# A change to a kernel

A Trainium2 kernel in raw Bass. Each change is traced through the code before it is run; then its result is given, and at the end why.

## The inputs

From the reference program:

~~~python
kernel_name = 'mk_recurrent_d2_jaxref_r8_69b37c'
~~~

The reference program's inputs, by name, type and shape:

~~~text
L0_attn_x: float32 [8, 512, 128]
L0_attn_Wq: float32 [128, 128]
L0_attn_bq: float32 [128]
L0_attn_Wk: float32 [128, 128]
L0_attn_bk: float32 [128]
L0_attn_Wv: float32 [128, 128]
L0_attn_bv: float32 [128]
L0_ffn_gate: float32 [128, 8]
L0_ffn_W1: float32 [8, 128, 256]
L0_ffn_b1: float32 [8, 256]
L0_ffn_W2: float32 [8, 256, 128]
L0_ffn_b2: float32 [8, 128]
L1_attn_norm_w: float32 [128]
L1_attn_in_proj_w: float32 [512, 128]
L1_attn_conv_w: float32 [256, 4]
L1_attn_conv_b: float32 [256]
L1_attn_x_proj_w: float32 [40, 256]
L1_attn_dt_proj_w: float32 [256, 8]
L1_attn_dt_proj_b: float32 [256]
L1_attn_A_log: float32 [256, 16]
L1_attn_D: float32 [256]
L1_attn_out_proj_w: float32 [128, 256]
L1_ffn_centroids: float32 [8, 128]
L1_ffn_gamma: float32 [8, 128]
L1_ffn_beta: float32 [8, 128]
L1_ffn_W1: float32 [8, 512, 128]
L1_ffn_b1: float32 [8, 512]
L1_ffn_W2: float32 [8, 128, 512]
L1_ffn_b2: float32 [8, 128]
~~~

## The kernel

This version passes the check below. Parts that the changes do not touch are left out, as marked.

~~~python
from contextlib import ExitStack
import numpy as np
import concourse.bass as bass
from concourse import mybir
F32 = mybir.dt.float32
BF16 = mybir.dt.bfloat16
I32, U32 = mybir.dt.int32, mybir.dt.uint32
ALU = mybir.AluOpType
ACT = mybir.ActivationFunctionType
AX = mybir.AxisListType
NB, T, D = 8, 512, 128
NT = T // 128
E = 8
H0, H1 = 256, 512
NCH = E * H0 // 128
ST = (T - E) // 128 + E
NG = -(-ST // 4)
HC = H1 // 128
DI, NS, TAPS, RANK = 256, 16, 4, 8
NH = DI // 128
STEPS = NS * NH
EPS = 1e-5
PAIRED = 1 + (NB - 3) // 2 * 2
PER = NCH // E
BANKS = 4
DECAYS = 4
STATES = 4
def chunk_steps():
    out = []
    for c in range(NCH + PER):
        if c < NCH:
            out.append(("h", c))
# ... lines 33 to 54 left out
def at(group, start, end, steps):
    return [(start + (end - start) * k / len(steps), group, s) for k, s in enumerate(steps)]
def each(name, n):
    return [(name, i) for i in range(n)]
PLACES = (
    at("C", 0.0000, 0.0040, [("xr", 0)]) + at("C", 0.0350, 0.0390, [("y", 0)]) + at("C", 0.0700, 0.0740, [("op", 0)])
    + at("A", 0.0000, 0.0100, [("xin", 0)]) + at("A", 0.0300, 0.0400, [("ln0", 0)]) + at("A", 0.0600, 0.0700, [("xT", 0)])
    + at("A", 0.0700, 0.1100, [("gl", 0), ("q", 0), ("k", 0), ("v", 0)])
    + at("A", 0.0889, 0.1016, [("gate", 0)]) + at("A", 0.1147, 0.1894, each("s", NT)) + at("A", 0.1530, 0.1580, [("gT", 0)])
    + at("A", 0.1953, 0.1993, [("b2", 0)]) + at("A", 0.1980, 0.2480, each("p", NT)) + at("A", 0.2783, 0.2883, [("o", 0)])
# ... lines 65 to 71 stand in the diff
    + at("H", 0.8983, 0.9083, [("fetch", 0)])
    + [(0.0, "F", ("w", 0))] + at("F", 0.0150, 0.8000, tile_steps())
    + [(max(0.0, (NH * n - 1.5) / STEPS), "F", ("c", n)) for n in range(NS)]
    + at("F", 0.8600, 0.9142, each("get", NT)) + at("F", 0.9676, 0.9716, [("ft", 0)]) + at("F", 0.9850, 0.9890, [("silu", 0)]))
PLACES.sort(key=lambda x: x[0])
# ... lines 77 to 83 stand in the diff
    return "".join(g for g in "AHFC" if 0 <= it + AHEAD[g] < NB)
def slots(groups):
    return [[(g, s) for t, g, s in PLACES if g in groups and int(t * STEPS) == k] for k in range(STEPS)]
JOBS = {g: [s for gg, s in ORDER if gg == g and (g, s[0]) not in NO_BANK] for g in "AHFC"}
BANK = {}
for _g, _s in ORDER:
    if (_g, _s[0]) not in NO_BANK:
        BANK[_g, _s] = len(BANK) % BANKS
IN_BANK = {g: [[s for s in JOBS[g] if BANK[g, s] == k] for k in range(BANKS)] for g in "AHFC"}
LINKS = {("dve", "A"): 32, ("dve", "H"): 48, ("pool", "A"): 2, ("pool", "H"): 8}
class Batch:
    def __init__(self, eng, reg, plus, products=None):
        self.eng, self.reg, self.plus = eng, reg, plus
        self.products = {1: reg} if products is None else products
    def __add__(self, n):
        return Batch(self.eng, self.reg, self.plus + n, self.products)
    def of(self, k, more=0):
        if self.reg is None:
            return self.plus * k + more
        if k not in self.products:
            self.products[k] = self.eng.snap(self.reg * k)
        return self.products[k] + (self.plus * k + more)
# ... lines 106 to 115 left out
def build(nc, ins, out, xs_dram, ys_dram, kept_dram):
    nc.disable_value_cache = True
    ctx = ExitStack()
    with ctx:
        def sb(name, shape, dt=F32):
            return ctx.enter_context(nc.sbuf_tensor(name, shape, dt))
        def sem(name):
            return ctx.enter_context(nc.semaphore(name))
# ... lines 124 to 126 left out
        W = {"b1r": hs[0:96, 0], "b2r": hs[0:96, 1, 0:D], "before": hs[:, 1, D:D + 128]}
# ... lines 128 to 137 left out
        Aneg = sb("Aneg", [128, NH * NS])
# ... lines 139 to 143 left out
        x_in = sb("x_in", [128, NT, D])
        x_tok = sb("x_tok", [128, NT, D])
        xr = sb("xr", [128, NT, D])
        ot = sb("ot", [128, NT, D])
        stats = sb("stats", [128, NT, 6])
        mv = sb("mv", [128, NT, 2])
# ... lines 150 to 156 stand in the diff
        hT = qkv[:, 1]
        ab, rl = qkv[:, 0:NH], qkv[:, NH:2 * NH]
        nmax = sb("nmax", [128, NT])
        rsum = sb("rsum", [128, NT])
# ... lines 161 to 170 stand in the diff
        gp = sb("gp", [128, NT, E])
        eq = sb("eq", [128, NT, E])
        oh1 = sb("oh1", [128, NT, E])
        oh2 = sb("oh2", [128, NT, E])
        gates = sb("gates", [128, NT, E])
# ... lines 176 to 188 stand in the diff
        dt8 = sb("dt8", [128, T])
        delta = sb("delta", [128, 2, NH, T])
        du = sb("du", [128, 2, NH, T])
        am = sb("am", [128, NT])
        alpha = sb("alpha", [128, 2, NT])
# ... lines 194 to 201 left out
        pos = sb("pos", [128, 2, NT], U32)
# ... lines 203 to 208 left out
        fe = sb("fe", [128, NT, D])
        g1 = ys[:, 0:4]
        diagD = sb("diagD", [128, 128])
        y1 = sb("y1", [128, T])
        dA = sb("dA", [128, DECAYS, T])
        st = sb("st", [128, STATES, T])
        Cs = sb("Cs", [128, 2, T])
        work = [ctx.enter_context(nc.psum_tensor(f"work{k}", [128, T], F32)) for k in range(BANKS)]
        b_row = [ctx.enter_context(nc.psum_tensor(f"b_row{k}", [128, T], F32)) for k in range(2)]
        dbu0 = ctx.enter_context(nc.psum_tensor("dbu0", [128, T], F32))
        yacc = ctx.enter_context(nc.psum_tensor("yacc", [128, T], F32))
        loads = {k: sem("load_" + k) for k in ("small", "ffn0", "mamba", "ffn1")}
        ready = {g: sem("ready" + g) for g in "AHFC"}
        free = {g: [sem(f"free{g}{k}") for k in range(BANKS)] for g in "AHFC"}
        chain = {k: sem("chain_%s_%s" % k) for k in LINKS}
# ... lines 224 to 232 stand in the diff
            return len(range(half, NG, 2))
        def weights_of(half):
            return len(range(half, ST, 2))
        def since(eng, semaphore, value):
            if not isinstance(value, int) or value > 0:
                eng.wait_ge(semaphore, value)
        def filled(eng, g, step, b):
            eng.wait_ge(ready[g], b.of(len(JOBS[g]), JOBS[g].index(step) + 1))
        def emptied(eng, g, step, b):
            k = BANK[g, step]
            eng.wait_ge(free[g][k], b.of(len(IN_BANK[g][k]), IN_BANK[g][k].index(step) + 1))
        def bank_free(eng, g, step, it, groups):
            k = BANK[g, step]
            def jobs_of(present):
                return [(gg, s) for gg, s in ORDER if gg in present and BANK.get((gg, s)) == k]
            run = jobs_of(groups)
            at = run.index((g, step))
            if at:
                gg, s = run[at - 1]
                emptied(eng, gg, s, it + AHEAD[gg])
            else:
                before = jobs_of(groups_of(it.plus - 1) if it.reg is None else "AHF")
# ... lines 255 to 265 stand in the diff
            return work[BANK[g, step]]
        def tiles(ap):
            return ap.rearrange("p (i d) -> p i d", i=NT)
        class Link:
            def __init__(self, eng, who, g, b):
                self.eng, self.key, self.b, self.n = eng, (who, g), b, 0
            def __call__(self, ins):
# ... lines 273 to 275 left out
                self.eng.wait_ge(chain[self.key], self.b.of(LINKS[self.key], self.n))
            def end(self):
                if self.n < LINKS[self.key]:
                    self.eng.sem_inc(chain[self.key], LINKS[self.key] - self.n)
        def run(eng, body, after_first=None, before_scan=None):
            const = Batch(eng, None, 0)
# ... lines 282 to 300 left out
        def _(sp):
            def load_x(b):
# ... lines 303 to 305 left out
                sp.dma_start(x_in[:], ins["x"][0][n].rearrange("(i p) d -> p i d", p=128)
                             ).then_inc(sig["x_in"], 16)
            def body(it, par, groups):
                for k in {1, 16, 16 * NG, 16 * NT, len(JOBS["F"])} | {len(x) for x in IN_BANK["F"]}:
                    it.of(k)
                for g, step in ORDER:
                    name, k = step
                    if g == "F" and g in groups:
                        b = it
                        tiles_k = min(4, ST - 4 * k)
                        if name == "w":
                            if k == 0:
                                sp.wait_ge(sig["pos"], b.of(1, 1))
                                if b.is_(0):
                                    sp.wait_ge(prep_dve, 4)
# ... lines 321 to 324 left out
                            sp.sem_inc(sig["sp_go"], 1)
                            e = sp.value_load(texp[0:1, par, k:k + 1], min_val=0, max_val=E - 1)
                            sp.dma_start(w1s[:, k % 2], W["w1f"][:, bass.ds(e * H1, H1)]).then_inc(w_ld[k % 2], 16)
                        elif name == "ld":
                            filled(sp, g, ("xs", k - 1), b)
                            sp.dma_start(xs_in[:, 0:tiles_k], xs_dram[4 * k:4 * k + tiles_k].rearrange("i p d -> p i d")
                                         ).then_inc(sig["xs_ld"], 16)
                        elif name == "st":
                            if k == 0:
                                since(sp, sig["got"], b.of(16 * NT))
                                sp.sem_inc(sig["sp_go"], 1)
# ... lines 336 to 340 left out
                    elif g == "A" and g in groups and name == "xin" and not it.is_(-2):
                        b = it + 2
                        sp.wait_ge(sig["x1"], b.of(1))
                        sp.sem_inc(sig["sp_go"], 1)
                        load_x(b)
                    elif g == "H" and g in groups and name == "fetch":
                        b = it + 1
                        if "F" in groups:
                            filled(sp, "F", ("xs", NG - 1), it)
                            sp.sem_inc(sig["sp_go"], 1)
                        sp.wait_ge(sig["put"], b.of(16 * NT, 16 * NT))
                        sp.dma_start(xs_in[:], xs_dram[0:4].rearrange("i p d -> p i d")).then_inc(sig["xs_ld"], 16)
                    elif g == "H" and g in groups and name == "keep":
                        b = it + 1
                        since(sp, sig["xr"], b.of(16, -16))
                        sp.sem_inc(sig["sp_go"], 1)
                        sp.wait_ge(sig["x1"], b.of(1, 1))
                        sp.dma_start(kept_dram[1 - par].rearrange("(i p) d -> p i d", p=128), x_tok[:]
                                     ).then_inc(sig["kept"], 16)
                    elif g == "C" and g in groups and name == "xr":
                        b = it + -1
                        since(sp, sig["ot"], b.of(1))
                        sp.sem_inc(sig["sp_go"], 1)
                        sp.wait_ge(sig["kept"], b.of(16, 16))
                        sp.dma_start(xr[:], kept_dram[1 - par].rearrange("(i p) d -> p i d", p=128)
                                     ).then_inc(sig["xr"], 16)
                    elif g == "C" and g in groups and name == "op":
                        b = it + -1
                        sp.wait_ge(sig["ot"], b.of(1, 1))
                        sp.dma_start(out[b.of(1)].rearrange("(i p) d -> p i d", p=128), ot[:]).then_inc(sig["out"], 16)
            load_x(Batch(sp, None, 0))
            for part, names in LOADS.items():
                for name in names:
                    sp.dma_start(W[name][96:96 + RANK] if name == "dtpT" else W[name][:], ins[name][0]).then_inc(loads[part], 16)
            sp.wait_ge(prep_dve, 1)
            for k in range(NG):
                n = min(4, ST - 4 * k)
                sp.dma_start(xs_dram[4 * k:4 * k + n].rearrange("i p d -> p i d"), fe[:, 0:n]).then_inc(sig["xs_zero"], 16)
            run(sp, body)
            sp.wait_ge(sig["out"], 16 * NB)
        @block.tensor
        def _(pe):
# ... lines 383 to 385 left out
            def a_step(g, step, it, par, groups):
# ... lines 387 to 432 left out
                elif name == "x1T":
                    pe.wait_ge(sig["xn1"], b.of(1, 1))
                    for t in range(NT):
                        last = nc.tensor.transpose(w[:, t * 128:(t + 1) * 128], xn1_tok[:, par, t], ident[:])
                elif name == "hT":
                    pe.wait_ge(sig["ht"], b.of(1, 1))
                    for t in range(NT):
                        last = nc.tensor.transpose(w[:, t * 128:(t + 1) * 128], ht_tok[:, t], ident[:])
                elif name in ("xi", "z"):
# ... lines 442 to 447 left out
                    last = mm(w[:], W["winT"][:, c * 128:(c + 1) * 128], hT, start=True, stop=True)
                elif name == "sc":
                    emptied(pe, g, ("x1T", 0), b)
# ... lines 451 to 455 left out
                elif name == "rk":
# ... lines 457 to 459 left out
                        mm(r, before_b[:], ohb[:, t], start=True, stop=(t == 0))
                        for m in range(t):
                            mm(r, ones_b[:], ohb[:, m], start=False, stop=(m == t - 1))
# ... lines 463 to 469 stand in the diff
                                  start=(h == 0), stop=(h == NH - 1))
                elif name == "dl":
                    emptied(pe, g, ("bc", 0), b)
# ... lines 473 to 478 left out
            def expert_step(step, b):
                g = "A"
# ... lines 481 to 483 left out
                w = bank(g, step)
# ... lines 485 to 504 left out
            def f_step(step, it, par, groups):
# ... lines 506 to 514 left out
                if name == "xs":
                    if i == 0:
                        pe.wait_ge(sig["pos"], b.of(1, 1))
                    pe.wait_ge(sig["xs_ld"], b.of(16 * NG, 16 * (i + 1)))
# ... lines 519 to 541 left out
                elif name == "c":
                    if i == 0:
                        pe.wait_ge(sig["bc3"], b.of(1, 1))
                    mm(w[:], row_of(NS + i), bc3[:, par], start=True, stop=True).then_inc(ready[g], 1)
            def spread(n, b, par):
                if n == 0:
                    pe.wait_ge(sig["bc3"], b.of(1, 1))
                since(pe, sig["scan"], b.of(STEPS, NH * (n - 1)))
                mm(b_row[n % 2][:], row_of(n), bc3[:, par], start=True, stop=True).then_inc(sig["B_in"], 1)
            def add_state(n, b, par):
# ... lines 552 to 555 left out
                pe.wait_ge(sig["P"], b.of(STEPS, s + 1))
                mm(yacc[:], ident[:], st[:, s % STATES], start=False, stop=(n == NS - 1)).then_inc(sig["y_sum0"], 1)
            def project(it, groups):
                b, par = it + -1, 1 - f_par[0]
                bank_free(pe, "C", ("op", 0), it, groups)
                pe.wait_ge(sig["yo"], b.of(1, 1))
# ... lines 562 to 565 left out
                last.then_inc(ready["C"], 1)
# ... lines 567 to 609 left out
        def _(act):
            def go(out, in_, func, **k):
                return nc.scalar.activation(out, in_, func, **k)
            def a_step(g, step, b, par):
                name, i = step
                fr = free[g][BANK[g, step]] if (g, name) not in NO_BANK else None
                w = bank(g, step) if (g, name) not in NO_BANK else None
                if name == "h":
# ... lines 618 to 620 left out
                    go(hid[:, i % 4], w[:], ACT.Relu, bias=W["b1a"][:, i:i + 1]).then_inc(fr, 1)
                elif name == "b2":
                    filled(act, g, step, b)
                    since(act, sig["acc"], b.of(E + 1))
                    go(acc[:], tiles(w[:]), ACT.Copy).then_inc(fr, 1)
                elif name == "xT":
                    filled(act, g, step, b)
                    since(act, sig["acc"], b.of(E + 1))
                    go(xnT[:], w[:], ACT.Copy).then_inc(fr, 1)
                elif name == "gl":
                    act.wait_ge(sig["g_in"], b.of(1, 1))
                    go(gp[:], gt[:], ACT.Exp).then_inc(sig["g_exp"], 1)
                elif name == "q":
                    filled(act, g, step, b)
                    go(qT, w[:], ACT.Identity, bias=bqs[:], scale=1.0 / D).then_inc(fr, 1)
                elif name == "k":
                    filled(act, g, step, b)
                    go(kT, w[:], ACT.Identity, bias=W["bk"][:]).then_inc(fr, 1)
                elif name == "s":
                    act.wait_ge(sig["smax"], b.of(NT, i + 1))
                    go(prob[:, i], w[:], ACT.Exp, bias=nmax[:, i:i + 1], accum_out=rsum[:, i:i + 1]).then_inc(fr, 1)
                elif name == "p":
                    filled(act, g, step, b)
                    go(probT[:, i], w[:], ACT.Copy).then_inc(fr, 1)
                elif name == "gT":
                    filled(act, g, step, b)
# ... lines 647 to 668 stand in the diff
                    go(bc3[:, par], w[0:96], ACT.Copy).then_inc(sig["bc_hi"], 1)
                elif name == "sc":
                    act.wait_ge(sig["hot"], b.of(1, 1))
                    go(alpha[:, par], am[:], ACT.Exp, scale=-1.0).then_inc(sig["a_exp"], 1)
# ... lines 673 to 685 stand in the diff
                if (g, name) not in NO_BANK:
                    filled(act, g, step, b)
                    w, fr = bank(g, step), free[g][BANK[g, step]]
                if name == "xs":
                    n = min(4, ST - 4 * i) * 128
                    go(xsT[:, i % 2, 0:n], w[:, 0:n], ACT.Copy).then_inc(fr, 1)
                elif name == "h":
                    if i >= 2:
                        filled(act, g, ("y", i - 2), b)
                    go(hsT[:, i % 2], w[:], ACT.Relu).then_inc(fr, 1)
                elif name == "y":
                    if i % 4 == 0:
                        k = i // 4
                        since(act, ys_out[k % 2], b.of(16 * stores_of(k % 2), 16 * (k // 2)))
                    if i == 0:
                        since(act, sig["s1"], b.of(1))
                    go(ys[:, i % 8], w[:, 0:D], ACT.Copy).then_inc(fr, 1)
# ... lines 703 to 708 stand in the diff
            def decay(s, b, par):
                n, h = divmod(s, NH)
                if n == 0:
                    act.wait_ge(sig["du%d" % h], b.of(1, 1))
                since(act, sig["scan"], b.of(STEPS, s - DECAYS + 1))
                go(dA[:, s % DECAYS], delta[:, par, h], ACT.Exp, scale=Aneg[:, h * NS + n:h * NS + n + 1]
                   ).then_inc(sig["dA"], 1)
            def do(g, step, it, par):
                if g in "AH":
                    a_step(g, step, it + AHEAD[g], 1 - par)
                elif g == "F":
                    f_step(step, it, par)
            def body(it, par, groups):
                if "F" in groups:
# ... lines 723 to 737 left out
            def decay_rates():
                act.wait_ge(loads["mamba"], 16 * len(LOADS["mamba"]))
                go(Aneg[:], W["alog"][:], ACT.Exp).then_inc(prep_act, 1)
# ... lines 741 to 746 left out
        def _(dve):
# ... lines 748 to 751 left out
            def moments(g, x, signal):
# ... lines 753 to 755 left out
                dve.sem_inc(sig["stats"], 1)
                for t in range(NT):
                    last = V.bn_aggr(mv[:, t], stats[:, t])
                last.then_inc(sig[signal], 1)
# ... lines 760 to 764 left out
                lk[g](V.tensor_tensor(hot[:], e[:], spread8(gr[:]), ALU.is_equal))
            def tiles8(t):
                return t[:].rearrange("p (i e) -> p i e", e=E)
# ... lines 768 to 779 stand in the diff
                w = bank(g, step) if (g, name) not in NO_BANK else None
                if name == "ln0":
                    since(dve, sig["du1"], b.of(1, -1))
                    dve.wait_ge(sig["x_in"], b.of(16, 16))
                    moments(g, x_in, "mean0")
                    dve.wait_ge(sig["rstd0"], b.of(1, 1))
                    for t in range(NT):
                        last = V.tensor_scalar(xn_tok[:, t], x_in[:, t], mv[:, t, 0:1], rstd[:, t:t + 1],
                                               ALU.subtract, ALU.mult)
                    last.then_inc(sig["xn0"], 1)
                elif name == "v":
                    filled(dve, g, step, b)
                    V.tensor_tensor(v_tok, tiles(w[:]), W["bv"][:].unsqueeze(1).broadcast_to([128, NT, D]), ALU.add
                                    ).then_inc(fr, 1)
                elif name == "s":
                    filled(dve, g, step, b)
                    V.tensor_reduce(nmax[:, i:i + 1], w[:], AX.X, ALU.max, negate=True).then_inc(sig["smax"], 1)
                elif name == "gl":
# ... lines 798 to 800 left out
                    V.tensor_tensor(gt[:], wl, spread8(gm[:]), ALU.subtract).then_inc(sig["g_in"], 1)
                    dve.wait_ge(sig["g_in"], b.of(1, 1))
                    dve.sem_inc(fr, 1)
                elif name == "gate":
# ... lines 805 to 812 left out
                    lk[g](V.tensor_tensor(oh1[:], oh1[:], oh2[:], ALU.add))
                    lk[g](V.tensor_tensor(gp[:], gp[:], oh1[:], ALU.mult))
                    lk[g](V.tensor_reduce(gm[:], gp[:], AX.X, ALU.add))
# ... lines 816 to 819 left out
                elif name == "m":
                    if i == 0:
                        dve.wait_ge(sig["gates"], b.of(1, 1))
                        emptied(dve, g, ("b2", 0), b)
                    else:
                        dve.wait_ge(sig["acc"], b.of(E + 1, i))
                    filled(dve, g, step, b)
                    for t in range(NT):
# ... lines 828 to 835 stand in the diff
                    lk[g](V.reciprocal(rs[:], rsum[:]))
                    V.tensor_tensor(s_tok, tiles(w[:]), rs[:].unsqueeze(2).broadcast_to([128, NT, D]), ALU.mult
# ... lines 838 to 848 stand in the diff
                    dve.wait_ge(sig["x1"], b.of(1, 1))
                    moments(g, x_tok, "mean1")
                    dve.wait_ge(sig["rstd1"], b.of(1, 1))
                    for t in range(NT):
# ... lines 853 to 882 stand in the diff
                    filled(dve, g, step, b)
                    wl = w[:, 0:NT * E].rearrange("p (i e) -> p i e", e=E)
                    first_max(g, wl, am, eq, ohr)
                    dve.sem_inc(free[g][BANK[g, step]], 1)
                    V.tensor_copy(ohb[:], ohr[:]).then_inc(sig["hot"], 1)
                    dve.wait_ge(sig["a_exp"], b.of(1, 1))
                    lk[g](V.tensor_scalar(alpha[:, par], alpha[:, par], 1.0, None, ALU.add))
                    V.reciprocal(alpha[:, par], alpha[:, par]).then_inc(sig["alpha"], 1)
                elif name == "rk":
                    filled(dve, g, step, b)
# ... lines 893 to 895 left out
                    lk[g](V.tensor_reduce(ntile[:], more[:], AX.X, ALU.add))
                    lk[g](V.tensor_tensor_scan(endt[:], ones8[:], ntile[:], 0.0, ALU.mult, ALU.add))
                    lk[g](V.tensor_tensor(upto[:], endt[0:1].unsqueeze(1).broadcast_to([1, ST, E]),
                                          W["tile_no"][:].unsqueeze(2).broadcast_to([1, ST, E]), ALU.is_le))
                    V.tensor_tensor(endt[:], endt[:], ntile[:], ALU.subtract)
                    lk[g](V.tensor_reduce(texf[:], upto[:], AX.X, ALU.add))
                    V.tensor_scalar(texp[:, par], texf[:], E - 1.0, None, ALU.min)
                    lk[g](V.scalar_tensor_tensor(posr[:], endt[:].unsqueeze(1).broadcast_to([128, NT, E]), 128.0,
                                                 before, ALU.mult, ALU.add))
                    dve.sem_inc(free[g][BANK[g, step]], 1)
# ... lines 906 to 928 stand in the diff
                    V.scalar_tensor_tensor(g1[:], g1[:], 1.0, fe[:], ALU.add, ALU.mult).then_inc(sig["g1"], 1)
            def scan_input(s, b, par):
                n, h = divmod(s, NH)
                if n == 0:
                    dve.wait_ge(sig["du%d" % h], b.of(1, 1))
                if h == 0:
                    dve.wait_ge(sig["B_in"], b.of(NS, n + 1))
                    since(dve, sig["scan"], b.of(STEPS, s - NH + 1))
                else:
                    dve.wait_ge(sig["dBu"], b.of(STEPS, s))
                V.tensor_tensor((dbu0, b_row[n % 2])[h][:], b_row[n % 2][:], du[:, par, h], ALU.mult).then_inc(sig["dBu"], 1)
            def scan(s, b):
                n, h = divmod(s, NH)
                dve.wait_ge(sig["dA"], b.of(STEPS, s + 1))
                dve.wait_ge(sig["dBu"], b.of(STEPS, s + 1))
                since(dve, sig["y_sum%d" % h], b.of(NS, n - STATES // NH + 1))
                V.tensor_tensor_scan(st[:, s % STATES], dA[:, s % DECAYS], (dbu0, b_row[n % 2])[h][:], 0.0,
# ... lines 946 to 966 stand in the diff
                elif g == "F":
                    f_step(step, it, par)
                else:
                    c_step(step, it + -1, 1 - par)
            def body(it, par, groups):
                for g in "AH":
                    lk[g] = Link(dve, "dve", g, it + AHEAD[g])
                if "F" in groups:
                    deal = slots(groups)
                    scan_input(0, it, par)
                    for s in range(STEPS):
                        if s + 1 < STEPS:
                            scan_input(s + 1, it, par)
                        scan(s, it)
# ... lines 981 to 989 left out
            def prepare():
# ... lines 991 to 995 left out
                def split(raw, parts, n):
                    own(V.tensor_copy(parts[:], raw))
                    own(V.tensor_tensor(raw, raw, parts[:], ALU.subtract))
                    V.tensor_copy(parts[32:64], raw[32:64])
                    own(V.tensor_copy(midp[64:96, 0:n], raw[64:96]))
                    own(V.tensor_tensor(parts[64:96], raw[64:96], midp[64:96, 0:n], ALU.subtract))
# ... lines 1002 to 1005 left out
                own(V.tensor_tensor(W["b1r"], yacc[0:96], W["b1r"], ALU.add))
                split(W["b1r"], b1p, H1)
                split(W["b2r"], b2p, D)
                dve.sem_inc(prep_dve, 1)
                dve.wait_ge(prep_act, 1)
                V.tensor_scalar(Aneg[:], Aneg[:], -1.0, None, ALU.mult).then_inc(prep_dve, 1)
# ... lines 1012 to 1017 stand in the diff
                dve.wait_ge(loads["ffn1"], 16 * len(LOADS["ffn1"]))
                V.memset(betaM, 0.0).then_inc(prep_memset, 1)
                dve.wait_ge(prep_memset, 1)
# ... lines 1021 to 1027 left out
            V.memset(fe[:], 0.0)
# ... lines 1029 to 1033 left out
            V.tensor_copy(before_b[:], W["before"])
# ... lines 1035 to 1037 left out
        def _(pool):
            G = nc.gpsimd
            lk = {}
            def a_step(g, step, b, par):
                name, i = step
                if name in ("ln0", "ln1"):
# ... lines 1044 to 1046 left out
                    last = G.tensor_tensor(rstd[:], ve[:], neghalf[:], ALU.pow)
                    if name == "ln0":
                        last.then_inc(sig["rstd0"], 1)
                    else:
                        lk[g](last)
                        lk[g](G.tensor_tensor(q2[:], rstd[:], rstd[:], ALU.mult))
                        lk[g](G.tensor_tensor(q2[:], q2[:], mv[:, :, 1], ALU.mult))
                        lk[g](G.tensor_tensor(q2[:], q2[:], eps[:], ALU.add))
                        G.tensor_tensor(rstd2[:], q2[:], neghalf[:], ALU.pow).then_inc(sig["rstd1"], 1)
                elif name == "put":
                    if i == 0:
                        pool.wait_ge(sig["pos"], b.of(1, 1))
                        if b.is_(0):
                            pool.wait_ge(sig["xs_zero"], 16 * NG)
                        since(pool, sig["xs_ld"], b.of(16 * NG))
                        pool.sem_inc(sig["go"], 1)
# ... lines 1063 to 1070 stand in the diff
                if name == "get":
                    if i == 0:
                        for k in range(2):
                            pool.wait_ge(ys_out[k], b.of(16 * stores_of(k), 16 * stores_of(k)))
                        since(pool, sig["g1"], b.of(1))
                        pool.sem_inc(sig["go"], 1)
                    G.indirect_dma_start(fe[:, i], None, ys_dram.rearrange("i p d -> (i p) d"),
                                         bass.IndirectOffsetOnAxis(pos[:, par, i:i + 1], 0)).then_inc(sig["got"], 16)
            def times_c(s, b):
                n, h = divmod(s, NH)
                if h == 0:
                    emptied(pool, "F", ("c", n), b)
                pool.wait_ge(sig["scan"], b.of(STEPS, s + 1))
                if (n, h) == (0, 1):
                    since(pool, sig["yo"], b.of(1))
                    G.tensor_tensor(y1[:], st[:, s % STATES], Cs[:, n % 2], ALU.mult).then_inc(sig["P"], 1)
                else:
                    G.tensor_tensor(st[:, s % STATES], st[:, s % STATES], Cs[:, n % 2], ALU.mult).then_inc(sig["P"], 1)
            def add_state(n, b):
                s = NH * n + 1
                pool.wait_ge(sig["P"], b.of(STEPS, s + 1))
                if n:
                    pool.wait_ge(sig["y_sum1"], b.of(NS, n))
                    G.tensor_tensor(y1[:], y1[:], st[:, s % STATES], ALU.add).then_inc(sig["y_sum1"], 1)
                else:
                    pool.sem_inc(sig["y_sum1"], 1)
            def do(g, step, it, par):
# ... lines 1098 to 1101 left out
                elif step[0] == "op":
                    b = it + -1
                    pool.wait_ge(sig["s1"], b.of(1, 1))
                    pool.wait_ge(sig["xr"], b.of(16, 16))
                    G.tensor_tensor(ot[:], ot[:], xr[:], ALU.add).then_inc(sig["ot"], 1)
# ... lines 1107 to 1128 left out
def layouts(i):
# ... lines 1130 to 1135 left out
    bc3 = np.concatenate([bcrows] * 3 + [xp[:RANK]], 0).T
# ... lines 1137 to 1177 left out
~~~

## The check

Each version is built for the chip and then run in the instruction-level simulator with its race detector on. The run must end, and the outputs must be finite and agree with the reference within bounds. A version can fail by a data race, a semaphore race, a deadlock, NaN or inf, wrong values, a read of memory that it has not written, or a refusal by the build. The simulator fills memory that was never written with NaN and refuses most reads of bytes that still belong to an earlier tile.

## Change 1, to the kernel above

~~~diff
--- before.py
+++ after.py
@@ -65,7 +65,7 @@
     + at("A", 0.2180, 0.8074, chunk_steps())
     + at("A", 0.8551, 0.8591, [("silu", 0)])
     + at("H", 0.0400, 0.0500, [("keep", 0)]) + at("H", 0.3100, 0.3200, [("ln1", 0)])
-    + at("H", 0.3700, 0.3904, [("x1T", 0), ("hT", 0)]) + at("H", 0.4304, 0.5204, each("xi", NH) + each("z", NH))
+    + at("H", 0.3700, 0.3904, [("x1T", 0), ("hT", 0)]) + at("H", 0.4304, 0.5204, [(k, h) for h in range(NH) for k in ("xi", "z", "u")])
     + at("H", 0.5610, 0.5710, [("sc", 0)]) + at("H", 0.6275, 0.6375, [("bc", 0)]) + at("H", 0.6583, 0.6983, each("dl", NH))
     + at("H", 0.7259, 0.7359, [("rk", 0)]) + at("H", 0.7424, 0.7524, [("ln", 0)]) + at("H", 0.7883, 0.8483, each("du", NH))
     + at("H", 0.7583, 0.8183, each("put", NT))
@@ -77,7 +77,7 @@
 ORDER = [(g, s) for _, g, s in PLACES]
 assert ORDER.index(("A", ("gT", 0))) < ORDER.index(("A", ("s", NT - 1)))
 NO_BANK = {("A", k) for k in ("xin", "ln0", "gate", "silu")} | {
-    ("H", k) for k in ("keep", "fetch", "ln1", "ln", "du", "put")} | {("C", "xr"), ("C", "y")} | {
+    ("H", k) for k in ("keep", "fetch", "ln1", "u", "ln", "du", "put")} | {("C", "xr"), ("C", "y")} | {
     ("F", k) for k in ("w", "ld", "st", "get", "ft", "silu")}
 AHEAD = {"A": 2, "H": 1, "F": 0, "C": -1}
 def groups_of(it):
@@ -150,7 +150,7 @@
         ve = sb("ve", [128, NT])
         rstd = sb("rstd", [128, NT])
         xnT = sb("xnT", [128, T])
-        qkv = sb("qkv", [128, 5, T])
+        qkv = sb("qkv", [128, 4, T])
         qT, kT = qkv[:, 0], qkv[:, 1]
         v_tok, xn_tok = (qkv[:, k].rearrange("p (i d) -> p i d", i=NT) for k in (2, 3))
         s_tok = ot[:]
@@ -161,10 +161,9 @@
         rs = sb("rs", [128, NT])
         prob = sb("prob", [128, NT, T])
         ht_tok = prob[:, 2].rearrange("p (i d) -> p i d", i=NT)
-        rest = prob[0:96, 3]
-        cv, ec = prob[:, 0:NH], prob[:, NH:2 * NH]
+        cv = prob[:, 0:NH]
         probT = sb("probT", [128, NT, T])
-        zr, ez = probT[:, 0:NH], probT[:, NH:2 * NH]
+        ez = probT[:, 0:NH]
         gm = sb("gm", [128, NT])
         gr = sb("gr", [128, NT])
         gt = sb("gt", [128, NT, E])
@@ -176,13 +175,11 @@
         gTf = sb("gTf", [E, T])
         midp = sb("midp", [96, T], BF16)
         hid = sb("hid", [128, 4, T])
-        se, tmp = (hid[:, k].rearrange("p (i d) -> p i d", i=NT) for k in (0, 2))
         acc = sb("acc", [128, NT, D])
         q2 = sb("q2", [128, NT])
         rstd2 = sb("rstd2", [128, NT])
         xn1_tok = sb("xn1_tok", [128, 2, NT, D])
         xn1T = sb("xn1T", [128, T])
-        xpad = qkv[:, 2:5].rearrange("p a b -> p (a b)")[:, 0:NH * (TAPS - 1 + T)].rearrange("p (h c) -> p h c", h=NH)
         u = sb("u", [128, 2, NH, T])
         zg = sb("zg", [128, 2, NH, T])
         bc3 = sb("bc3", [96, 2, T], BF16)
@@ -224,9 +221,9 @@
         prep_act, prep_pe, prep_dve, prep_own, prep_memset = (sem("prep_" + k) for k in ("act", "pe", "dve", "own", "memset"))
         sig = {n: sem(n) for n in (
             "x_in", "stats", "mean0", "rstd0", "xn0", "smax", "g_in", "g_exp", "gates", "gT", "hot",
-            "siluA_e", "acc", "x1", "mean1", "rstd1", "xn1", "ht", "cv", "pos", "put", "go", "sp_go", "kept", "xr", "xs_ld", "w_ld0", "w_ld1", "xs_zero", "ys_out0", "ys_out1", "got", "ec", "u", "zg", "bc_hi", "bc3",
-            "e_out", "sp", "e_kept", "du0", "du1", "a_exp", "alpha", "r1", "siluF_e",
-            "g1", "B_in", "dA", "dBu", "scan", "P", "y_sum0", "y_sum1", "y1", "yo", "s1", "ot", "out")}
+            "siluA_e", "acc", "x1", "mean1", "rstd1", "xn1", "ht", "cv", "pos", "put", "go", "sp_go", "kept", "xr", "xs_ld", "w_ld0", "w_ld1", "xs_zero", "ys_out0", "ys_out1", "got", "ec", "ez", "bc_hi", "bc3",
+            "ab", "e_out", "e_one", "sp", "du0", "du1", "a_exp", "alpha", "r0", "r1", "siluF_e",
+            "g1", "B_in", "dA", "dBu", "scan", "P", "y_sum0", "y_sum1", "y0", "y1", "yo", "opx", "s1", "ot", "out")}
         ys_out = (sig["ys_out0"], sig["ys_out1"])
         w_ld = (sig["w_ld0"], sig["w_ld1"])
         def stores_of(half):
@@ -255,11 +252,6 @@
                 if before:
                     gg, s = before[-1]
                     emptied(eng, gg, s, it + (AHEAD[gg] - 1))
-        def finish_delta(eng, vector, link, h, b, par):
-            eng.wait_ge(sig["e_kept"], b.of(NH, h + 1))
-            eng.wait_ge(sig["sp"], b.of(NH, h + 1))
-            link(vector.tensor_tensor(delta[:, par, h], rl[:, h], cv[:, h], ALU.add))
-            vector.tensor_tensor(du[:, par, h], delta[:, par, h], u[:, par, h], ALU.mult).then_inc(sig["du%d" % h], 1)
         def row_of(n):
             return sel_b[:, n:n + 1].broadcast_to([96, 128])
         def bank(g, step):
@@ -463,7 +455,8 @@
                     for m in range(NT):
                         last = mm(w[:, NT * E:(NT + 1) * E], ones_b[:], ohb[:, m], start=(m == 0), stop=(m == NT - 1))
                 elif name == "bc":
-                    pe.wait_ge(sig["u"], b.of(NH, NH))
+                    for h in range(NH):
+                        emptied(pe, g, ("xi", h), b)
                     rows = 96 + RANK
                     for h in range(NH):
                         last = mm(w[0:rows], W["xpBC"][:, h * rows:(h + 1) * rows], u[:, par, h],
@@ -647,22 +640,24 @@
                     go(gTf[:], w[0:E], ACT.Copy).then_inc(fr, 1)
                 elif name == "silu":
                     act.wait_ge(sig["acc"], b.of(E + 1, E))
-                    go(se, acc[:], ACT.Tanh).then_inc(sig["siluA_e"], 1)
+                    go(tiles(bank(g, ("m", E - 1))[:]), acc[:], ACT.Tanh).then_inc(sig["siluA_e"], 1)
                 elif name == "x1T":
                     filled(act, g, step, b)
                     go(xn1T[:], w[:], ACT.Copy).then_inc(fr, 1)
                 elif name == "hT":
                     filled(act, g, step, b)
                     go(hT, w[:], ACT.Copy).then_inc(fr, 1)
-                elif name == "xi":
-                    filled(act, g, step, b)
-                    go(xpad[:, i, TAPS - 1:], w[:], ACT.Copy).then_inc(fr, 1)
+                elif name == "ln1":
+                    act.wait_ge(sig["xn1"], b.of(1, 1))
+                    for t in range(NT):
+                        last = go(ht_tok[:, t], xn1_tok[:, par, t], ACT.Copy, scale=rstd2[:, t:t + 1])
+                    last.then_inc(sig["ht"], 1)
                 elif name == "z":
                     filled(act, g, step, b)
-                    go(zr[:, i], w[:], ACT.Copy, scale=0.5)
-                    go(ez[:, i], w[:], ACT.Tanh, scale=0.5).then_inc(fr, 1)
+                    go(ez[:, i], w[:], ACT.Tanh, scale=0.5).then_inc(sig["ez"], 1)
+                elif name == "u":
                     act.wait_ge(sig["cv"], b.of(NH, i + 1))
-                    go(ec[:, i], cv[:, i], ACT.Tanh).then_inc(sig["ec"], 1)
+                    go(bank(g, ("xi", i))[:], cv[:, i], ACT.Tanh).then_inc(sig["ec"], 1)
                 elif name == "bc":
                     filled(act, g, step, b)
                     go(dt8[96:96 + RANK], w[96:96 + RANK], ACT.Copy)
@@ -673,13 +668,15 @@
                 elif name == "dl":
                     filled(act, g, step, b)
                     go(rl[:, i], w[:], ACT.Relu, bias=W["dtb"][:, i:i + 1])
-                    go(ab[:, i], w[:], ACT.Abs, bias=W["dtb"][:, i:i + 1]).then_inc(fr, 1)
-                    emptied(act, g, step, b)
+                    go(ab[:, i], w[:], ACT.Abs, bias=W["dtb"][:, i:i + 1]).then_inc(sig["ab"], 1)
+                    act.wait_ge(sig["ab"], b.of(NH, i + 1))
                     go(ab[:, i], ab[:, i], ACT.Exp, scale=-1.0).then_inc(sig["e_out"], 1)
+                    act.wait_ge(sig["e_out"], b.of(NH, i + 1))
+                    go(w[:], ab[:, i], ACT.Identity, bias=1.0).then_inc(sig["e_one"], 1)
                 elif name == "ln":
                     for h in range(NH):
-                        act.wait_ge(sig["e_out"], b.of(NH, h + 1))
-                        go(cv[:, h], ab[:, h], ACT.Ln, bias=1.0).then_inc(sig["sp"], 1)
+                        act.wait_ge(sig["e_one"], b.of(NH, h + 1))
+                        go(cv[:, h], bank(g, ("dl", h))[:], ACT.Ln).then_inc(sig["sp"], 1)
             def f_step(step, b, par):
                 g = "F"
                 name, i = step
@@ -703,6 +700,12 @@
                 elif name == "c":
                     since(act, sig["P"], b.of(STEPS, NH * (i - 1)))
                     go(Cs[:, i % 2], w[:], ACT.Copy).then_inc(fr, 1)
+                elif name == "ft":
+                    act.wait_ge(sig["got"], b.of(16 * NT, 16 * NT))
+                    act.wait_ge(sig["alpha"], b.of(1, 1))
+                    for t in range(NT):
+                        last = go(fe[:, t], fe[:, t], ACT.Copy, scale=alpha[:, par, t:t + 1])
+                    last.then_inc(sig["r0"], 1)
                 elif name == "silu":
                     act.wait_ge(sig["r1"], b.of(1, 1))
                     go(g1[:], fe[:], ACT.Tanh, scale=0.5).then_inc(sig["siluF_e"], 1)
@@ -768,12 +771,12 @@
             def split_rest(g, step, b, dst, head, signal):
                 w = bank(g, step)
                 dve.wait_ge(sig[head], b.of(1, 1))
-                k = V.tensor_tensor(rest, w[0:96], dst, ALU.subtract)
-                k.then_inc(free[g][BANK[g, step]], 1)
-                emptied(dve, g, step, b)
-                V.tensor_copy(dst[32:64], rest[32:64])
-                lk[g](V.tensor_copy(midp[64:96], rest[64:96]))
-                V.tensor_tensor(dst[64:96], rest[64:96], midp[64:96], ALU.subtract).then_inc(sig[signal], 1)
+                lk[g](V.tensor_tensor(w[0:96], w[0:96], dst, ALU.subtract))
+                V.tensor_copy(dst[32:64], w[32:64])
+                lk[g](V.tensor_copy(midp[64:96], w[64:96]))
+                V.tensor_tensor(dst[64:96], w[64:96], midp[64:96], ALU.subtract).then_inc(sig[signal], 1)
+                dve.wait_ge(sig[signal], b.of(1, 1))
+                dve.sem_inc(free[g][BANK[g, step]], 1)
             def a_step(g, step, b, par, with_a):
                 name, i = step
                 fr = free[g][BANK[g, step]] if (g, name) not in NO_BANK else None
@@ -828,8 +831,9 @@
                         last = V.scalar_tensor_tensor(acc[:, t], w[:, t * 128:(t + 1) * 128], gates[:, t, i:i + 1],
                                                       acc[:, t], ALU.mult, ALU.add)
                     last.then_inc(sig["acc"], 1)
-                    dve.wait_ge(sig["acc"], b.of(E + 1, i + 1))
-                    dve.sem_inc(fr, 1)
+                    if i < E - 1:
+                        dve.wait_ge(sig["acc"], b.of(E + 1, i + 1))
+                        dve.sem_inc(fr, 1)
                 elif name == "o":
                     filled(dve, g, step, b)
                     since(dve, sig["out"], b.of(16, -32))
@@ -838,11 +842,14 @@
                                     ).then_inc(fr, 1)
                 elif name == "silu":
                     dve.wait_ge(sig["siluA_e"], b.of(1, 1))
-                    lk[g](V.scalar_tensor_tensor(tmp, se, 1.0, acc[:], ALU.add, ALU.mult))
+                    r = tiles(bank(g, ("m", E - 1))[:])
+                    lk[g](V.scalar_tensor_tensor(r, r, 1.0, acc[:], ALU.add, ALU.mult))
                     dve.sem_inc(sig["acc"], 1)
-                    lk[g](V.tensor_tensor(tmp, tmp, s_tok, ALU.mult))
+                    lk[g](V.tensor_tensor(r, r, s_tok, ALU.mult))
                     since(dve, sig["kept"], b.of(16))
-                    V.tensor_tensor(x_tok[:], x_in[:], tmp, ALU.add).then_inc(sig["x1"], 1)
+                    V.tensor_tensor(x_tok[:], x_in[:], r, ALU.add).then_inc(sig["x1"], 1)
+                    dve.wait_ge(sig["x1"], b.of(1, 1))
+                    dve.sem_inc(free[g][BANK[g, ("m", E - 1)]], 1)
                 elif name == "ln1":
                     if with_a:
                         filled(dve, "A", ("o", 0), b + 1)
@@ -853,30 +860,24 @@
                         last = V.tensor_scalar(xn1_tok[:, par, t], x_tok[:, t], mv[:, t, 0:1], rstd[:, t:t + 1],
                                                ALU.subtract, ALU.mult)
                     last.then_inc(sig["xn1"], 1)
-                    dve.wait_ge(sig["xn1"], b.of(1, 1))
-                    for t in range(NT):
-                        last = V.tensor_scalar(ht_tok[:, t], xn1_tok[:, par, t], rstd2[:, t:t + 1], None, ALU.mult)
-                    last.then_inc(sig["ht"], 1)
-                    lk[g](V.memset(xpad[:, :, 0:TAPS - 1], 0.0))
                 elif name == "xi":
-                    emptied(dve, g, step, b)
+                    filled(dve, g, step, b)
                     cw = W["conv_w"]
-                    lk[g](V.tensor_scalar(cv[:, i], xpad[:, i, 0:T], cw[:, i * TAPS:i * TAPS + 1],
-                                          W["conv_b"][:, i:i + 1], ALU.mult, ALU.add))
-                    for k in range(1, TAPS):
-                        last = V.scalar_tensor_tensor(cv[:, i], xpad[:, i, k:k + T],
-                                                      cw[:, i * TAPS + k:i * TAPS + k + 1], cv[:, i],
-                                                      ALU.mult, ALU.add)
-                        if k < TAPS - 1:
+                    k = i * TAPS + TAPS - 1
+                    lk[g](V.tensor_scalar(cv[:, i], w[:], cw[:, k:k + 1], W["conv_b"][:, i:i + 1], ALU.mult, ALU.add))
+                    for back in range(1, TAPS):
+                        last = V.scalar_tensor_tensor(cv[:, i, back:], w[:, 0:T - back], cw[:, k - back:k - back + 1],
+                                                      cv[:, i, back:], ALU.mult, ALU.add)
+                        if back < TAPS - 1:
                             lk[g](last)
                     last.then_inc(sig["cv"], 1)
                 elif name == "z":
+                    dve.wait_ge(sig["ez"], b.of(NH, i + 1))
+                    V.scalar_tensor_tensor(zg[:, par, i], ez[:, i], 1.0, w[:], ALU.add, ALU.mult).then_inc(fr, 1)
+                elif name == "u":
                     dve.wait_ge(sig["ec"], b.of(NH, i + 1))
-                    V.scalar_tensor_tensor(u[:, par, i], ec[:, i], 1.0, cv[:, i], ALU.add, ALU.mult
-                                           ).then_inc(sig["u"], 1)
-                    emptied(dve, g, step, b)
-                    V.scalar_tensor_tensor(zg[:, par, i], ez[:, i], 1.0, zr[:, i], ALU.add, ALU.mult
-                                           ).then_inc(sig["zg"], 1)
+                    V.scalar_tensor_tensor(u[:, par, i], bank(g, ("xi", i))[:], 1.0, cv[:, i], ALU.add, ALU.mult
+                                           ).then_inc(free[g][BANK[g, ("xi", i)]], 1)
                 elif name == "bc":
                     split_rest(g, step, b, bc3[:, par], "bc_hi", "bc3")
                 elif name == "sc":
@@ -906,23 +907,20 @@
                     lk[g](V.tensor_tensor(posr[:], posr[:], ohr[:], ALU.mult))
                     lk[g](V.tensor_reduce(posf[:], posr[:], AX.X, ALU.add))
                     V.tensor_copy(pos[:, par], posf[:]).then_inc(sig["pos"], 1)
-                elif name == "dl":
-                    dve.wait_ge(sig["e_out"], b.of(NH, i + 1))
-                    lk[g](V.tensor_scalar(ez[:, i], ab[:, i], 1.0, -1.0, ALU.add, ALU.add))
-                    lk[g](V.scalar_tensor_tensor(ez[:, i], ez[:, i], -1.0, ab[:, i], ALU.mult, ALU.add))
-                    V.tensor_tensor(rl[:, i], rl[:, i], ez[:, i], ALU.add).then_inc(sig["e_kept"], 1)
-                elif name == "du" and i == 0:
-                    finish_delta(dve, V, lk[g], i, b, par)
+                elif name == "du":
+                    dve.wait_ge(sig["sp"], b.of(NH, i + 1))
+                    r = bank(g, ("dl", i))
+                    lk[g](V.scalar_tensor_tensor(r[:], r[:], 1.0, ab[:, i], ALU.subtract, ALU.subtract))
+                    lk[g](V.tensor_tensor(r[:], rl[:, i], r[:], ALU.subtract))
+                    V.tensor_tensor(delta[:, par, i], r[:], cv[:, i], ALU.add).then_inc(free[g][BANK[g, ("dl", i)]], 1)
+                    emptied(dve, g, ("dl", i), b)
+                    V.tensor_tensor(du[:, par, i], delta[:, par, i], u[:, par, i], ALU.mult).then_inc(sig["du%d" % i], 1)
             def f_step(step, b, par):
                 g = "F"
                 name, i = step
                 if name == "ft":
-                    dve.wait_ge(sig["got"], b.of(16 * NT, 16 * NT))
-                    dve.wait_ge(sig["alpha"], b.of(1, 1))
-                    for t in range(NT):
-                        last = V.scalar_tensor_tensor(fe[:, t], fe[:, t], alpha[:, par, t:t + 1],
-                                                      xn1_tok[:, par, t], ALU.mult, ALU.add)
-                    last.then_inc(sig["r1"], 1)
+                    dve.wait_ge(sig["r0"], b.of(1, 1))
+                    V.tensor_tensor(fe[:], fe[:], xn1_tok[:, par], ALU.add).then_inc(sig["r1"], 1)
                     dve.wait_ge(sig["r1"], b.of(1, 1))
                 elif name == "silu":
                     dve.wait_ge(sig["siluF_e"], b.of(1, 1))
@@ -946,21 +944,24 @@
                                      ALU.mult, ALU.add).then_inc(sig["scan"], 1)
             def c_step(step, b, par):
                 if step[0] == "y":
+                    dve.wait_ge(sig["y_sum0"], b.of(NS, NS))
+                    V.tensor_tensor(du[:, par, 0], yacc[:], zg[:, par, 0], ALU.mult).then_inc(sig["y0"], 1)
                     dve.wait_ge(sig["y_sum1"], b.of(NS, NS))
-                    V.scalar_tensor_tensor(du[:, par, 1], u[:, par, 1], W["dskip"][:, 1:2], y1[:], ALU.mult, ALU.add
+                    dve.wait_ge(sig["y0"], b.of(1, 1))
+                    V.scalar_tensor_tensor(yacc[:], u[:, par, 1], W["dskip"][:, 1:2], y1[:], ALU.mult, ALU.add
                                            ).then_inc(sig["y1"], 1)
-                    dve.wait_ge(sig["y_sum0"], b.of(NS, NS))
-                    V.tensor_tensor(du[:, par, 0], yacc[:], zg[:, par, 0], ALU.mult)
                     dve.wait_ge(sig["y1"], b.of(1, 1))
-                    V.tensor_tensor(du[:, par, 1], du[:, par, 1], zg[:, par, 1], ALU.mult).then_inc(sig["yo"], 1)
+                    V.tensor_tensor(du[:, par, 1], yacc[:], zg[:, par, 1], ALU.mult).then_inc(sig["yo"], 1)
                 elif step[0] == "op":
                     filled(dve, "C", step, b)
                     since(dve, sig["out"], b.of(16))
-                    V.tensor_tensor(ot[:], tiles(bank("C", step)[:]), xn1_tok[:, par], ALU.add
-                                    ).then_inc(free["C"][BANK["C", step]], 1)
-                    emptied(dve, "C", step, b)
+                    r = tiles(bank("C", step)[:])
+                    V.tensor_tensor(r, r, xn1_tok[:, par], ALU.add).then_inc(sig["opx"], 1)
+                    dve.wait_ge(sig["opx"], b.of(1, 1))
                     dve.wait_ge(sig["g1"], b.of(1, 1))
-                    V.scalar_tensor_tensor(ot[:], ot[:], 0.5, g1[:], ALU.mult, ALU.mult).then_inc(sig["s1"], 1)
+                    V.scalar_tensor_tensor(ot[:], r, 0.5, g1[:], ALU.mult, ALU.mult).then_inc(sig["s1"], 1)
+                    dve.wait_ge(sig["s1"], b.of(1, 1))
+                    dve.sem_inc(free["C"][BANK["C", step]], 1)
             def do(g, step, it, par, groups):
                 if g in "AH":
                     a_step(g, step, it + AHEAD[g], 1 - par, "A" in groups)
@@ -1012,6 +1013,7 @@
             def after_first():
                 dve.wait_ge(loads["mamba"], 16 * len(LOADS["mamba"]))
                 V.tensor_scalar(diagD[:], ident[:], W["dskip"][:, 0:1], None, ALU.mult)
+                V.tensor_scalar(W["woutT"][:], W["woutT"][:], 0.5, None, ALU.mult)
                 V.tensor_scalar(W["conv_w"][:], W["conv_w"][:], 0.5, None, ALU.mult)
                 V.tensor_scalar(W["conv_b"][:], W["conv_b"][:], 0.5, None, ALU.mult)
                 V.tensor_scalar(W["winT"][:], W["winT"][:], W["norm_w"][:], None, ALU.mult).then_inc(prep_dve, 1)
@@ -1063,8 +1065,6 @@
                     G.indirect_dma_start(xs_dram.rearrange("i p d -> (i p) d"),
                                          bass.IndirectOffsetOnAxis(pos[:, par, i:i + 1], 0),
                                          xn1_tok[:, par, i], None).then_inc(sig["put"], 16)
-                elif name == "du" and i == 1:
-                    finish_delta(pool, G, lk[g], i, b, par)
             def f_step(step, b, par):
                 g = "F"
                 name, i = step
~~~

### Trace

**Step 1. The hunks in order.**
- PLACES: H order becomes xi0, z0, u0, xi1, z1, u1 over 0.4304 to 0.5204.
- NO_BANK gains ("H","u").
- qkv shrinks from 5 to 4 T-blocks. rest, ec, zr, se, tmp and xpad vanish.
- sig: drops u, zg, e_kept. Adds ez, ab, e_one, r0, y0, opx.
- finish_delta is removed.
- PE bc waits on `emptied(pe, g, ("xi", h), b)`.
- ACT: silu writes tanh into the bank of m7. ln1 makes ht_tok. z writes ez. u writes into the xi bank. dl writes 1+e back into its bank. ln reads it. ft scales fe.
- DVE: split_rest works in PSUM. m7 does not free its bank, silu does. xi convolves from PSUM. z and u free their banks. du frees the dl bank. ft is an add. y uses yacc as scratch. op works in its bank.
- woutT is scaled by 0.5.
- Pool loses du1.

**Step 2. Arithmetic of the new forms.**
- z: before, zg = (tanh(z/2)+1)·z/2. Now it is (tanh+1)·z, and woutT is halved, so the product agrees.
- du: r = (1+e) rounded. Then r-1-ab is the negative of the rounding residue, rl - r adds that residue, and + cv follows. This equals the old `ez` correction.
- Convolution: k = i·4+3 is the tap of the current sample, and back = 1..3 uses k-back on w[0:T-back] into cv[back:]. This matches the zero-padded form for i = 0 (taps 3,2,1,0) and i = 1 (7,6,5,4).

**Step 3. Operand rules.** Does any DVE instruction take two tensors from PSUM? split_rest reads w and dst (SBUF). u reads the xi bank and cv. silu reads r with acc, s_tok and x_in. y reads yacc with zg, while u and y1 are SBUF. op reads r with xn1_tok, then g1. Each has one PSUM tensor, and all PSUM writes are fp32 tiles. The Trainium skill's PSUM page allows this. No Pool instruction gained a PSUM operand, since `du` left Pool.

**Step 4. Data handoffs.** ACT ln1 reads rstd2, written by Pool under rstd1. DVE waits for `rstd1` before it issues xn1, and ACT waits on `xn1`, so the order holds. ez: ACT increments `ez`, and DVE waits for NH·b+i+1. u: ACT waits for `cv`, incremented after the last tap read of the bank. The write of tanh into the xi bank then follows every DVE read. ft: `r0` precedes the add and `r1` follows it.

**Step 5. How banks are recycled.** `BANK[_g, _s] = len(BANK) % BANKS` deals banks 0,1,2,3 in strict ORDER. With all groups present, the fourth bank job after any job therefore shares its bank. bank_free finds `run[at - 1]` and waits `emptied(eng, gg, s, ...)`. So a job held long blocks PE at the fourth job after it, and everything later on PE's in-order queue with it. How far does each new hold reach?

**Step 6. The m7 hold.** If chunk_steps holds 16 h and 8 m entries (lines after 33 are left out), m7 stands at 0.2180 + 0.5894·23/24 = 0.7828. The release is at silu, 0.8551. Bank jobs after m7 are any last F jobs under 0.8 and c14 at 26.5/32 = 0.8281. Whether four jobs fall inside depends on the unseen tail of tile_steps. This is left open and not counted.

**Step 7. The xi hold.** xi0 is at 0.4304 and u0 at 0.4604. Between them are an A job near 0.4390, z0 at 0.4454, c8 at 14.5/32 = 0.4531, and perhaps one F job. That gives three or four. With four, PE stops at a job before u0 in ORDER. The exact F positions are in left-out lines, so this is borderline.

**Step 8. The dl hold.** Before, ACT freed the bank within its own dl step: `go(ab[:, i], w[:], ACT.Abs, ...).then_inc(fr, 1)`. Now that instruction increments `ab`, and the only increment of the dl bank's free semaphore is DVE's `V.tensor_tensor(delta[:, par, i], r[:], cv[:, i], ALU.add).then_inc(free[g][BANK[g, ("dl", i)]], 1)` in the du step. dl0 stands at 0.6583, dl1 at 0.6783, du0 at 0.7883, du1 at 0.8183. How many bank jobs lie in the gap?
- A chunk jobs: k=18 at 0.6600, 19 at 0.6846, 20 at 0.7092, 21 at 0.7337, 22 at 0.7583.
- H: dl1 at 0.6783, rk at 0.7259.
- F c: c12 at 22.5/32 = 0.7031, c13 at 0.7656.
- F tile jobs: ST = 3+8 = 11, so 3 xs, 11 h and 11 y over 0.785, about four in this gap.

That is about a dozen jobs, where only three fit before the bank comes round again. Even with no tile job counted, the fourth after dl0 is A18, dl1, A19, c12. So the job X that shares dl0's bank stands at 0.7031 at the latest, ahead of rk at 0.7259.

**Step 9. Following the cycle at it = 0, groups "AHF".** PE issues dl0. At X, bank_free asks `emptied(pe, "H", ("dl", 0), b)`. That count is reached only when DVE runs du0, slot int(0.7883·32) = 25. DVE takes its slots in order, and rk is in slot int(0.7259·32) = 23, where it executes `filled(dve, g, step, b)` on ready["H"]. PE's rk matmuls stand behind X on PE's queue. So DVE at rk waits for PE, and PE at X waits for DVE's du0. Could ACT break it? ACT has no increment of that free semaphore left, and its `ln` step only raises `sp`. Could Pool? Its du branch is gone and it never touched this semaphore. Nothing breaks the cycle.

**Step 10. Does PE really keep ORDER?** PE's body (lines 567 to 609) is left out. bank_free takes the predecessor from ORDER and JOBS indices count ready[g] in ORDER, so the printed protocol assumes it. Even if PE ran ahead of the others, X would still precede rk. dl1 adds the same cycle: its fourth successor also precedes du1. An earlier stop at it = -1 (groups "AH") is possible if an A or H job before du0 shares dl0's bank.

**Step 11. Remaining places.** In op, the bank is freed after `s1`, and g1 is waited for inside the hold. op is at 0.07 and g1 comes from the F silu at 0.985 of the previous iteration, so it precedes. yacc as scratch in y relies on PE's hidden wait before the next add_state (lines 552 to 555), which is not printed. bc now waits for both xi banks freed by u0 and u1, at 0.5054 at the latest and before 0.6275.

**Step 12. Weighing.** The arithmetic, operand rules and handoffs hold. The dl banks are kept from 0.6583 to 0.7883 while four banks are dealt round robin, and PE, DVE and the rk step close a cycle on every schedule by it = 0. The xi hold is a possible earlier form of the same fault. The forecast is a deadlock.

Verdict before the run: it deadlocks (chance of passing: 10 in 100).

### Result

The version deadlocked.

~~~text
DeadlockException: Deadlock detected!
simulate(): machine quiescent with 9 timeline(s) still parked — deadlock:
  Core 0: PE waits for ACT, ACT waits for PE.
  The program has branches, so an instruction said to be still to come may never run.
  Core 0: PE is stuck at I-2213 (EventSemaphore, just before kernel.py:492): freeH3 (Sem115) is 3 and must be >= 4. ACT I-11036 (Activation, kernel.py:605) would add 1, but comes 80 instructions after I-10900, where ACT is stuck; 20 more instructions would add to it.
  Core 0: ACT is stuck at I-10900 (EventSemaphore, just before kernel.py:605): readyA (Sem104) is 75 and must be >= 77. PE I-2221 (Matmult, kernel.py:492) would add 1, but comes 8 instructions after I-2213, where PE is stuck; 164 more instructions would add to it.
  Core 0: DVE is stuck at I-14217 (TensorScalarPtr, kernel.py:831): readyA (Sem104) is 75 and must be >= 76. PE I-2221 (Matmult, kernel.py:492) would add 1, but comes 8 instructions after I-2213, where PE is stuck; 164 more instructions would add to it.
  Core 0: SP is stuck at I-98 (DMACopy, kernel.py:344): put (Sem153) is 0 and must be >= 64. PL I-18899 (DMACopy, kernel.py:1065) would add 16, but comes 2 instructions after I-18896, where PL is stuck; 23 more instructions would add to it.
  Core 0: PL is stuck at I-18896 (EventSemaphore, just before kernel.py:1065): pos (Sem152) is 0 and must b
~~~

## Trying a fix

Steps 8 and 10 found this fault. The message shows it at it = -1: PE waits for freeH3 ≥ 4 (dl0's release, likely) before the matmul giving DVE readyA ≥ 76 and ACT 77, and DVE's du0 comes later. This repair gives 1+e SBUF storage; ez is idle.

~~~diff
--- before.py
+++ after.py
@@ -223,5 +223,5 @@
             "x_in", "stats", "mean0", "rstd0", "xn0", "smax", "g_in", "g_exp", "gates", "gT", "hot",
             "siluA_e", "acc", "x1", "mean1", "rstd1", "xn1", "ht", "cv", "pos", "put", "go", "sp_go", "kept", "xr", "xs_ld", "w_ld0", "w_ld1", "xs_zero", "ys_out0", "ys_out1", "got", "ec", "ez", "bc_hi", "bc3",
-            "ab", "e_out", "e_one", "sp", "du0", "du1", "a_exp", "alpha", "r0", "r1", "siluF_e",
+            "dsum", "e_out", "e_one", "sp", "du0", "du1", "a_exp", "alpha", "r0", "r1", "siluF_e",
             "g1", "B_in", "dA", "dBu", "scan", "P", "y_sum0", "y_sum1", "y0", "y1", "yo", "opx", "s1", "ot", "out")}
         ys_out = (sig["ys_out0"], sig["ys_out1"])
@@ -669,13 +669,13 @@
                     filled(act, g, step, b)
                     go(rl[:, i], w[:], ACT.Relu, bias=W["dtb"][:, i:i + 1])
-                    go(ab[:, i], w[:], ACT.Abs, bias=W["dtb"][:, i:i + 1]).then_inc(sig["ab"], 1)
-                    act.wait_ge(sig["ab"], b.of(NH, i + 1))
+                    go(ab[:, i], w[:], ACT.Abs, bias=W["dtb"][:, i:i + 1]).then_inc(fr, 1)
+                    emptied(act, g, step, b)
                     go(ab[:, i], ab[:, i], ACT.Exp, scale=-1.0).then_inc(sig["e_out"], 1)
                     act.wait_ge(sig["e_out"], b.of(NH, i + 1))
-                    go(w[:], ab[:, i], ACT.Identity, bias=1.0).then_inc(sig["e_one"], 1)
+                    go(ez[:, i], ab[:, i], ACT.Identity, bias=1.0).then_inc(sig["e_one"], 1)
                 elif name == "ln":
                     for h in range(NH):
                         act.wait_ge(sig["e_one"], b.of(NH, h + 1))
-                        go(cv[:, h], bank(g, ("dl", h))[:], ACT.Ln).then_inc(sig["sp"], 1)
+                        go(cv[:, h], ez[:, h], ACT.Ln).then_inc(sig["sp"], 1)
             def f_step(step, b, par):
                 g = "F"
@@ -910,9 +910,9 @@
                 elif name == "du":
                     dve.wait_ge(sig["sp"], b.of(NH, i + 1))
-                    r = bank(g, ("dl", i))
-                    lk[g](V.scalar_tensor_tensor(r[:], r[:], 1.0, ab[:, i], ALU.subtract, ALU.subtract))
-                    lk[g](V.tensor_tensor(r[:], rl[:, i], r[:], ALU.subtract))
-                    V.tensor_tensor(delta[:, par, i], r[:], cv[:, i], ALU.add).then_inc(free[g][BANK[g, ("dl", i)]], 1)
-                    emptied(dve, g, ("dl", i), b)
+                    r = ez[:, i]
+                    lk[g](V.scalar_tensor_tensor(r, r, 1.0, ab[:, i], ALU.subtract, ALU.subtract))
+                    lk[g](V.tensor_tensor(r, rl[:, i], r, ALU.subtract))
+                    V.tensor_tensor(delta[:, par, i], r, cv[:, i], ALU.add).then_inc(sig["dsum"], 1)
+                    dve.wait_ge(sig["dsum"], b.of(NH, i + 1))
                     V.tensor_tensor(du[:, par, i], delta[:, par, i], u[:, par, i], ALU.mult).then_inc(sig["du%d" % i], 1)
             def f_step(step, b, par):
~~~

ACT frees each dl bank at Abs again, so PE no longer needs DVE's du. ez is last read in z, before u1 and bc, and next overwritten by p after ln0's du1 wait; space, link count and number of semaphores stay unchanged. The xi holds look just short of four bank jobs, which rests on left-out positions. A stall there at it = 0, or a hazard in the yacc scratch, may still show. Chance of passing: 77 in 100.

The patched version deadlocked.

~~~text
DeadlockException: Deadlock detected!
simulate(): machine quiescent with 9 timeline(s) still parked — deadlock:
  Core 0: ACT waits for PE, PE waits for DVE, DVE waits for ACT.
  The program has branches, so an instruction said to be still to come may never run.
  Core 0: ACT is stuck at I-11058 (EventSemaphore, just before kernel.py:605): readyF (Sem106) is 21 and must be >= 22. PE I-2857 (Matmult, kernel.py:538) would add 1, but PE is stuck at it; 224 more instructions would add to it.
  Core 0: PE is stuck at I-2857 (Matmult, kernel.py:538): freeH0 (Sem112) is 3 and must be >= 4. DVE I-14535 (TensorScalarPtr, kernel.py:879) would add 1, but DVE is stuck at it; 14 more instructions would add to it.
[cut]
~~~

### A second try, on top of the first

The dl stall is gone; the same fault in the xi bank, which step 7 suspected, now shows. ACT waits for readyF ≥ 22, given by PE's matmul at 538, the F step c (likely c8, at 0.4531). PE waits there for freeH0 ≥ 4. Only DVE's u instruction at 879 releases xi, and it needs ec from ACT's u0 at 0.4604, behind ACT's c8. The likely jobs after xi0 are A's near 0.4390, z0, one F tile job and c8, the fourth. The line set off by the change is u's increment of the xi bank's free semaphore. Here the bank is to be freed after the last tap, so tanh goes to SBUF: prob's upper half, its old place, is idle. PE's bc then needs its own signal that u is written. xi1 is mended alike.

~~~diff
--- before.py
+++ after.py
@@ -162,5 +162,5 @@
         prob = sb("prob", [128, NT, T])
         ht_tok = prob[:, 2].rearrange("p (i d) -> p i d", i=NT)
-        cv = prob[:, 0:NH]
+        cv, ec = prob[:, 0:NH], prob[:, NH:2 * NH]
         probT = sb("probT", [128, NT, T])
         ez = probT[:, 0:NH]
@@ -223,5 +223,5 @@
             "x_in", "stats", "mean0", "rstd0", "xn0", "smax", "g_in", "g_exp", "gates", "gT", "hot",
             "siluA_e", "acc", "x1", "mean1", "rstd1", "xn1", "ht", "cv", "pos", "put", "go", "sp_go", "kept", "xr", "xs_ld", "w_ld0", "w_ld1", "xs_zero", "ys_out0", "ys_out1", "got", "ec", "ez", "bc_hi", "bc3",
-            "dsum", "e_out", "e_one", "sp", "du0", "du1", "a_exp", "alpha", "r0", "r1", "siluF_e",
+            "u", "dsum", "e_out", "e_one", "sp", "du0", "du1", "a_exp", "alpha", "r0", "r1", "siluF_e",
             "g1", "B_in", "dA", "dBu", "scan", "P", "y_sum0", "y_sum1", "y0", "y1", "yo", "opx", "s1", "ot", "out")}
         ys_out = (sig["ys_out0"], sig["ys_out1"])
@@ -456,6 +456,5 @@
                         last = mm(w[:, NT * E:(NT + 1) * E], ones_b[:], ohb[:, m], start=(m == 0), stop=(m == NT - 1))
                 elif name == "bc":
-                    for h in range(NH):
-                        emptied(pe, g, ("xi", h), b)
+                    pe.wait_ge(sig["u"], b.of(NH, NH))
                     rows = 96 + RANK
                     for h in range(NH):
@@ -658,5 +657,5 @@
                 elif name == "u":
                     act.wait_ge(sig["cv"], b.of(NH, i + 1))
-                    go(bank(g, ("xi", i))[:], cv[:, i], ACT.Tanh).then_inc(sig["ec"], 1)
+                    go(ec[:, i], cv[:, i], ACT.Tanh).then_inc(sig["ec"], 1)
                 elif name == "bc":
                     filled(act, g, step, b)
@@ -872,4 +871,6 @@
                             lk[g](last)
                     last.then_inc(sig["cv"], 1)
+                    dve.wait_ge(sig["cv"], b.of(NH, i + 1))
+                    dve.sem_inc(fr, 1)
                 elif name == "z":
                     dve.wait_ge(sig["ez"], b.of(NH, i + 1))
@@ -877,6 +878,6 @@
                 elif name == "u":
                     dve.wait_ge(sig["ec"], b.of(NH, i + 1))
-                    V.scalar_tensor_tensor(u[:, par, i], bank(g, ("xi", i))[:], 1.0, cv[:, i], ALU.add, ALU.mult
-                                           ).then_inc(free[g][BANK[g, ("xi", i)]], 1)
+                    V.scalar_tensor_tensor(u[:, par, i], ec[:, i], 1.0, cv[:, i], ALU.add, ALU.mult
+                                           ).then_inc(sig["u"], 1)
                 elif name == "bc":
                     split_rest(g, step, b, bc3[:, par], "bc_hi", "bc3")
~~~

Each xi bank is now released in its own DVE step, before u0 or u1, so c8 can run and ACT reaches u0. PE's bc waits for both u writes. ec reuses bytes of ht_tok, whose PE reads precede xi, and adds no space; one semaphore is added. Of the longer holds only m7's remains, with likely too few jobs behind it to close a cycle. The yacc scratch is still untested and weighs most. Chance of passing: 80 in 100.

The patched version passed the check.

The run confirms the two repairs together; the first did not pass alone, the second was never run alone, and no chip ran the patched version. The patch cures both holds by giving tanh and 1+e SBUF space, the part of the change it gives up. In the first cause, "the matmul giving DVE readyA ≥ 76 and ACT 77" is false: it adds one, to 76; a later one gives 77. "Just short of four bank jobs" guessed at left-out lines, and the second run refuted it. In the second try, "Of the longer holds only m7's remains" is false: the z, `split_rest` and op steps, and xi itself, also release their banks later than before the change, and the run passed with them.

## Why change 1 failed

The rule comes from the code: `BANK` deals four banks in `ORDER`, and PE issues in order. A job may not wait for a bank whose release stands, on the releasing engine's queue, behind a wait for that job or for a later one of PE's.

Before the change the xi and dl steps kept it: `go(xpad[:, i, TAPS - 1:], w[:], ACT.Copy).then_inc(fr, 1)` and the `ACT.Abs` form with `.then_inc(fr, 1)` freed each bank in the step that took it, so no later step stood between.

The second fault adds one rule: the release may run through another engine. DVE's u step waits for a tanh that ACT reaches only after the jobs dealt before it, so those jobs must not need the xi bank. It could show only once the F jobs ran too. A chip would hang in both cases, since the waits are unsatisfiable.

The trace in hindsight. The forecast was right. Step 8 decided it: the dl bank is held from 0.6583 to 0.7883 across about a dozen jobs. Step 9 is false in "DVE at rk waits for PE": DVE stands at the A m step. Steps 8 and 9 overstate that DVE's du holds the only increment of that free semaphore and that ACT has none left: it is shared by all H jobs of the bank, and the message shows ACT still adding to freeH3, though none of ACT's increments is dl's. Step 8's list also omits chunk 23 at 0.7828, which stands before du0. Step 12 is false in "PE, DVE and the rk step close a cycle": the chunk 19 m closes it, at it = -1. Step 10 had left that earlier stop open, and the result settles it.

Steps 6 and 7 rested on unseen `tile_steps` lines. Step 7's doubt was sound: with dl mended, the xi hold deadlocked. It is not the "earlier form" that step 12 names, since the first run got past the first xi holds and the stall came with the F jobs. The patched version keeps the m7 release in silu and yacc as scratch, and passes.

To carry over. When a change delays the release of a round-robin PSUM bank, list every job dealt between the take and the new release, and check whether the one that reuses the bank, or a job behind it on PE's queue, is needed by the releasing engine, or by an engine it waits for, before it gets there. Start with the first partial iteration, where fewer groups run, then repeat with all groups and for every bank held longer.
